# A change to a kernel

A Trainium2 kernel in raw Bass. Each change is traced through the code before it is run; then its result is given, and at the end why.

## The inputs

The reference program's inputs, by name, type and shape:

~~~text
L0_attn_hidden_states: float32 [1, 2048, 128]
L0_attn_Wq: float32 [128, 128]
L0_attn_bq: float32 [128]
L0_attn_Wk: float32 [128, 128]
L0_attn_bk: float32 [128]
L0_attn_Wv: float32 [128, 128]
L0_attn_bv: float32 [128]
L0_attn_Wo: float32 [128, 128]
L0_attn_bo: float32 [128]
L0_attn_rel_W: float32 [3, 256]
L0_attn_rel_b: float32 [3]
L0_attn_logical_bias: float32 [16, 3]
L0_attn_gate_W: float32 [16, 128]
L0_attn_gate_b: float32 [16]
L0_ffn_Wqkv: float32 [6, 128, 3072]
L0_ffn_q_scale: float32 [6, 64]
L0_ffn_k_scale: float32 [6, 64]
L0_ffn_Wo: float32 [6, 1024, 128]
L0_ffn_ln_g: float32 [6, 128]
L0_ffn_ln_b: float32 [6, 128]
L0_ffn_W1: float32 [6, 128, 682]
L0_ffn_b1: float32 [6, 682]
L0_ffn_W2: float32 [6, 341, 128]
L0_ffn_b2: float32 [6, 128]
~~~

## The kernel

This version passes the check below. Parts that the changes do not touch are left out, as marked.

~~~python
from contextlib import ExitStack
import numpy as np
import concourse.bass as bass
from concourse import mybir
ALU = mybir.AluOpType
ACT = mybir.ActivationFunctionType
F32 = mybir.dt.float32
BF16 = mybir.dt.bfloat16
FP16 = mybir.dt.float16
AX = mybir.AxisListType
P = 128
S = 2048
D = 128
NB = S // P
H, HD = 16, 8
HH = H // 2
G = 16
NG = P // G
TERMS = ((0, 0), (0, 1), (0, 2), (1, 0), (1, 1), (2, 0))
GUARD_ROW = len(TERMS) * HD
# ... lines 21 to 23 left out
NT = LAYERS * NB
LH, LD = 16, 64
PAIRS = LH // 2
INNER = LH * LD
WIN = 32
NW = P // WIN
# ... lines 30 to 35 left out
def prepare(nc, io, keep):
    with ExitStack() as ctx:
        sb = lambda n, s, d=F32: ctx.enter_context(nc.sbuf_tensor(n, s, d))
        sem = lambda n: ctx.enter_context(nc.semaphore(n))
        x_in, kst, f, a_col = keep["x_res"], keep["kst"], keep["f"], keep["a_col"]
        ident, tmask, dmask = keep["ident"], keep["tmask"], keep["dmask"]
# ... lines 42 to 66 left out
        kpart = sb("kpart", [P, 3, S], BF16)
        qpart = sb("qpart", [P, 3, S], BF16)
# ... lines 69 to 72 left out
        ones = sb("ones", [3, S], BF16)
# ... lines 74 to 81 left out
        cast = sem("prep_cast")
        gate_x = sem("prep_gate_x")
        rs = sem("prep_rstd")
        picks = sem("prep_picks")
# ... lines 86 to 92 stand in the diff
        W_T, SMALL, XNT, TOK, K_P, F_P, Q_P, V_P, PICK = 0, 1, 2, 6, 7, 11, 19, 23, 27
        GROUPS = 31
# ... lines 95 to 97 left out
        block = ctx.enter_context(nc.Block())
        @block.vector
        def _(dve):
# ... lines 101 to 117 left out
            dve.tensor_copy(smallT[:], bank(SMALL)[:, 0:H + 6]).then_inc(ev_dve, 1)
# ... lines 119 to 164 left out
                dve.tensor_tensor(keep["v9"][:, 4 * c:4 * (c + 1), :, 0:HD],
                                  bank(V_P + c).rearrange("p (b h d) -> p b h d", b=4, h=H),
                                  bv_rows[:].rearrange("p (h d) -> p h d", h=H).unsqueeze(1).broadcast_to([P, 4, H, HD]),
                                  ALU.add).then_inc(ev_dve, 1)
# ... lines 169 to 185 left out
            dve.scalar_tensor_tensor(keep["coef"][:].rearrange("p g h -> p (g h)"), cpart[:, 1, :], tmask[:, 1:2], cfull[:],
                                     ALU.mult, ALU.add)
        @block.scalar
        def _(sc):
# ... lines 190 to 221 left out
        def _(pe):
            def bank(g):
                if g >= 8:
                    sem_, count = evicted[g - 8]
# ... lines 226 to 273 left out
        def _(g):
            g.memset(half[:], -0.5).then_inc(pool, 1)
            g.memset(ones[:], 1.0).then_inc(pool, 1)
            g.wait_ge(v, marks["var"])
            g.tensor_scalar(mv[:, :, 1], mv[:, :, 1], 1e-5, None, ALU.add).then_inc(pool, 1)
            g.wait_ge(pool, 3)
            g.tensor_tensor(rstd[:], mv[:, :, 1], half[:], ALU.pow).then_inc(rs, 1)
            g.wait_ge(row_ld, 16 * ROWS)
            g.wait_ge(v, marks["xn", 3])
            g.tensor_tensor(x_in[:], x_in[:], bo_rows[:].unsqueeze(1).broadcast_to([P, NB, D]), ALU.add).then_inc(bo_done, 1)
        @block.sync
        def _(sp):
# ... lines 286 to 289 left out
            for dst, src in ((ident[:], io["ident"]), (w_nat[:, 1, :], io["Wk"]), (gate_nat[:], io["gate_W"]),
                             (rel_nat[:], io["rel_W"].rearrange("k (a d) -> k a d", a=2))):
                sp.dma_start(dst, src).then_inc(w_ld, 16)
            count = 0
            for dst, src in (
                (rel_b_rows[:], rows(io["rel_b"])), (gate_b_rows[:], rows(io["gate_b"])),
                (lb_rows[:], rows(io["logical_bias"])), (bv_rows[:], rows(io["bv"])), (bo_rows[:], rows(io["bo"])),
                (tmask[:], io["tmask"]), (dmask[:], io["dmask"]),
            ):
# ... lines 299 to 340 stand in the diff
        prob = sb("prob", [P, 2, HH * P])
        colmax = sb("colmax", [P, 2, HH * P])
# ... lines 343 to 352 left out
        guardT = sb("guardT", [2 * 3 * HH // 2, P], BF16)
        outT = sb("outT", [P, 2, P])
# ... lines 355 to 363 stand in the diff
        a_done = sem("a_done")
        a_read = sem("a_read")
# ... lines 366 to 369 left out
        m_done = sem("m_done")
        m_read = sem("m_read")
# ... lines 372 to 380 stand in the diff
        x_first = sem("x_first")
        x_done = sem("x_done")
# ... lines 383 to 399 left out
        p_parts = io["p_parts"]
# ... lines 401 to 407 stand in the diff
            ev = {}
# ... lines 409 to 451 left out
        def _(pe):
# ... lines 453 to 542 left out
            pe.wait_ge(zero_o, 1)
# ... lines 544 to 549 stand in the diff
                relations(psS[:, slot_of("a", a - LEAD)], 0, ul, ja).then_inc(a_done, 1)
# ... lines 551 to 566 left out
        def _(act):
# ... lines 568 to 573 left out
            def clamp(n, q, r, par):
                act.wait_ge(own_done, n // 4 + 1)
                if not (isinstance(n, int) and n < 2):
                    act.wait_ge(x_first, n - 1) if early(n - 2) else act.wait_ge(x_done, n - 1 - FIRST)
                    act.wait_ge(e2_done, n - 1)
                act.activation(top[:, r], f[:, 1, quarter(q)], ACT.Relu, bias=own[:, par, 1:2]).then_inc(u_done, 1)
# ... lines 580 to 584 left out
            def pair_exp(n, r, par):
                act.wait_ge(x_first, n + 1) if early(n) else act.wait_ge(x_done, n + 1 - FIRST)
# ... lines 587 to 593 left out
            def guards(read, ul):
                act.wait_ge(m_read, read)
                par, half = (ul // 2) % 2, ul % 2
                for hp in range(2):
                    r = 64 * hp + GUARD_ROW
                    dst = qst[r:r + 3, par, HH // 2 * half:HH // 2 * (half + 1), :]
                    act.dma_start(dst, guardT[12 * hp:12 * (hp + 1), :]).then_inc(guard_dma, 16)
            def body(it, first=False, last=False):
                for st in range(4 * NB):
# ... lines 603 to 608 left out
                    if opens and o == 0:
                        clamp(n, q, r, par)
                    if closes and o == 2:
                        first_part(n - 1, 1 - r)
                    if opens and o == 2:
# ... lines 614 to 623 stand in the diff
            body(0, first=True)
# ... lines 625 to 628 left out
        def _(pool):
            def copy_own(blk, par):
                src = a_col[:, blk, :] if isinstance(blk, int) else a_col[:, bass.ds(blk, 1), :].rearrange("p a m -> p (a m)")
                if not (isinstance(blk, int) and blk < 2):
                    pool.wait_ge(re_done, (blk - 1) * 4)
                    take_waits(pool, pool_waits)
                pool.tensor_copy(own[:, par, :], src).then_inc(own_done, 1)
# ... lines 636 to 640 left out
            def total(n, r):
                pool.wait_ge(re_done, n + 1)
                pool.wait_ge(rr_done, 4 * n - 4)
                pool.tensor_tensor(tot[:, r], rel[:, r, 0], rel[:, r, 1], ALU.add).then_inc(s1_done, 1)
                pool.wait_ge(s1_done, n + 1 - FIRST)
                pool.wait_ge(e2_done, n + 1)
                pool.tensor_tensor(tot[:, r], tot[:, r], rec[:, r], ALU.add).then_inc(s_done, 1)
            def scaled(n, r):
                pool.wait_ge(rr_done, 4 * n + 4)
                pool.tensor_tensor(rel[:, r], rel[:, r], rec[:, r].unsqueeze(1).broadcast_to([P, 2, QW]), ALU.mult)\
                    .then_inc(pm_done, 1)
            def low_part(n, r):
                pool.wait_ge(hi_done, n + 1)
                pool.tensor_tensor(stage[:, r, :, 1, :], rel[:, r], stage[:, r, :, 0, :], ALU.subtract).then_inc(lo_done, 1)
            def diagonal(block_no, par):
                g0 = block_no * NG
                src = coef[:, g0:g0 + NG, :] if isinstance(g0, int) else coef[:, bass.ds(g0, NG), :]
# ... lines 658 to 668 stand in the diff
                    par = (k + EARLY) // 4 % 2
                    if closes:
                        scaled(n - 1, 1 - r)
                    if opens:
                        pair_args(n, q, r)
                    if closes:
# ... lines 675 to 680 stand in the diff
                        take_waits(pool, pool_waits)
# ... lines 682 to 704 stand in the diff
            body(7, last=True)
        @block.vector
        def _(dve):
            def a_max(a, st, ul, ja):
                dve.wait_ge(a_done, a + 1)
                src, dst = psS[:, slot_of("a", st)].rearrange("p a b -> p (a b)"), colmax[:, ul % 2, :]
                if ja == 0:
                    dve.tensor_copy(dst, src).then_inc(a_read, 1)
                else:
                    dve.wait_ge(a_read, a)
                    dve.tensor_tensor(dst, src, dst, ALU.max).then_inc(a_read, 1)
            def largest(n, q, r, par):
                dve.wait_ge(u_done, n + 1)
                dve.scalar_tensor_tensor(top[:, r], f[:, 0, quarter(q)], own[:, par, 0:1], top[:, r], ALU.add, ALU.max)\
                   .then_inc(top_done, 1)
            def recip(n, r, part):
                if part == 0:
                    dve.wait_ge(s_first, n + 1) if early(n) else dve.wait_ge(s_done, n + 1 - FIRST)
                cols = slice(P * part, P * (part + 1))
                dve.reciprocal(rec[:, r, cols], tot[:, r, cols]).then_inc(rr_done, 1)
            def first_args(n):
                dve.wait_ge(top_done, n + 1)
                if n >= 2:
                    dve.wait_ge(lo_done, n - 1)
                args_of(dve, n, n % 4, n % 2).then_inc(x_first, 1)
            def first_total(n):
                r = n % 2
                dve.wait_ge(re_done, n + 1)
                dve.tensor_tensor(tot[:, r], rel[:, r, 0], rel[:, r, 1], ALU.add).then_inc(s1_first, 1)
# ... lines 734 to 736 left out
            def read_m(kind, n, unit, chain):
# ... lines 738 to 742 left out
                if kind in ("max0", "max1"):
                    u = 1 if kind == "max1" else 0
                    dve.tensor_reduce(rmax[:, 4 * u:4 * u + 4], psM[:].rearrange("p (h j) -> p h j", h=4), AX.X,
                                      ALU.max).then_inc(m_read, 1)
                    if u:
                        dve.wait_ge(m_read, n + 1)
# ... lines 749 to 755 left out
                elif kind == "guard":
                    if not (isinstance(unit, int) and unit < 0):
                        dve.wait_ge(guard_dma, (unit + 1) * 16 * 2)
                    dve.tensor_copy(guardT[:], psM[0:3 * HH, 0:P]).then_inc(m_read, 1)
                elif kind == "out":
                    o = psM[:, 0:2 * P].rearrange("p (h r) -> p h r", r=32)
                    link(dve.reciprocal(rden[:], o[:, :, HD]))
                    half = read_m.half
                    dve.tensor_tensor(heads[:, D // 2 * half:D // 2 * (half + 1)].rearrange("p (h d) -> p h d", d=HD),
                                      o[:, :, 0:HD], rden[:].unsqueeze(2).broadcast_to([P, HH, HD]), ALU.mult)\
                        .then_inc(m_read, 1)
                elif kind == "heads":
# ... lines 768 to 781 stand in the diff
                    for s_, kd in unit_events(w, first, last).items():
# ... lines 783 to 790 left out
            def body(it, first=False, last=False):
                for st in range(4 * NB):
# ... lines 793 to 806 left out
                    if opens and o == 1:
                        largest(n, q, r, (k + EARLY) // 4 % 2)
                    if closes and o == 0:
                        recip(n - 1, 1 - r, 3)
# ... lines 811 to 826 stand in the diff
                        ul, ja = divmod(a, NB)
# ... lines 828 to 846 left out
        def _(sp):
            def queries(block_no, par):
                t0 = block_no * P
                for hp in range(2):
                    src = io["q_stack"].rearrange("r (pair hp) s -> hp r pair s", hp=2)[hp]
                    src = src[:, :, t0:t0 + P] if isinstance(t0, int) else src[:, :, bass.ds(t0, P)]
                    sp.dma_start(qst[64 * hp:64 * hp + GUARD_ROW, par], src).then_inc(q_dma[par], 16)
# ... lines 854 to 878 left out
            def body(it, first=False, last=False):
                for ul in range(4):
                    blk = it * 2 + ul // 2
                    if ul % 2 == 0 and not (first and ul == 0) and not (last and ul == 2):
                        sp.wait_ge(b_done, blk * (2 * NB))
# ... lines 884 to 889 left out
            def local_first():
                hd = LD // 2
                vec = lambda name, lo, n: io[name][0:1, lo:lo + n].rearrange("a f -> (a f)").partition_broadcast(P)
                sp.dma_start(shared["wq0"][:], io["Wqkv"][0, :, 0:INNER]).then_inc(shared["first_dma"], 16)
                sp.dma_start(shared["wk0"][:], io["Wqkv"][0, :, INNER:2 * INNER]).then_inc(shared["first_dma"], 16)
                sp.dma_start(shared["rope01"][:], io["rope"][:, 0:2, :]).then_inc(shared["first_dma"], 16)
                for i, name in enumerate(("q_scale", "k_scale")):
                    for o, lo, w in ((0, 0, LD), (LD, hd, hd), (LD + hd, 0, hd)):
                        sp.dma_start(shared["scale_rows"][:, 0, 2 * LD * i + o:2 * LD * i + o + w], vec(name, lo, w))\
                          .then_inc(shared["first_dma"], 16)
            def store(blk, read):
# ... lines 901 to 907 stand in the diff
                quarter_out(n, n % 4, n % 2, n // 4, n // 4)
# ... lines 909 to 911 left out
                body(it)
# ... lines 913 to 926 stand in the diff
def local_layers(nc, io, shared):
    with ExitStack() as ctx:
        sb = lambda n, s, d=F32: ctx.enter_context(nc.sbuf_tensor(n, s, d))
        sem = lambda n: ctx.enter_context(nc.semaphore(n))
        wqkv = [[shared["wq0"], shared["wk0"], sb("wv0", [P, INNER])], [sb(f"w{i}1", [P, INNER]) for i in "qkv"]]
# ... lines 932 to 935 left out
        b2_rows = sb("b2_rows", [P, 2, D])
# ... lines 937 to 945 stand in the diff
        sq = sb("sq", [P, INNER])
# ... lines 947 to 958 left out
        v2 = sb("v2", [P, 2, NW, 2, PAIRS, LD])
        mx = sb("mx", [P, LH])
        pr = sb("pr", [P, 2, PAIRS, 2, 2 * WIN])
# ... lines 962 to 964 left out
        ot = sb("ot", [P, INNER])
# ... lines 966 to 972 stand in the diff
        half1 = sb("half1", [P, LH])
        xn = sb("xn2", [P, D])
        xnT = sb("xnT2", [P, P])
        gl = sb("gl", [P, 3, P])
# ... lines 977 to 987 stand in the diff
            gelu_done g_done w2_done b2_done xmb_done x3_done v_ready tab_done out_dma""".split()
# ... lines 989 to 994 stand in the diff
        x1b_dma = [sem("x1b_dma0"), sem("x1b_dma1")]
        def load(sp, l, parts=(0, 1, 2)):
            par = l % 2
            vec = lambda name, lo, n: io[name][l:l + 1, lo:lo + n]
            rows = lambda name, lo, n: vec(name, lo, n).rearrange("a f -> (a f)").partition_broadcast(P)
            col = lambda name, lo, n: vec(name, lo, n).rearrange("a f -> f a")
# ... lines 1001 to 1018 left out
            if l == 0:
                sp.dma_start(*wqkv_part(2)).then_inc(v0_dma, 16)
                for dst, src in rest:
                    sp.dma_start(dst, src).then_inc(w0_dma, 16)
# ... lines 1023 to 1046 left out
        LAST = NT - NB
        def has(n):
            return 0 <= n < NT
        with nc.Block() as block:
            @block.tensor
            def _(pe):
# ... lines 1053 to 1067 left out
                for s in STEPS:
# ... lines 1069 to 1150 left out
                    if has(n):
# ... lines 1152 to 1156 left out
                        for i in range(PAIRS):
                            for w in range(NW):
                                last = pe.matmul(o[WIN * w:WIN * (w + 1), P * i:P * (i + 1)], prT[:, i, WIN * w:WIN * (w + 1)],
                                                 v2[:, par, w, :, i, :], start=True, stop=True, skip_group_check=True)
                        last.then_inc(m["pv2_done"], 1)
                    n = s + 1
                    if has(n):
# ... lines 1164 to 1170 stand in the diff
            @block.scalar
            def _(act):
                def copy(dst, src, ready):
                    act.activation(dst, src, ACT.Copy).then_inc(m[ready], 1)
                act.dma_start(mask32[:], io["mask"]).then_inc(m["mask_dma"], 16)
                act.dma_start(rope[:], io["rope"][:, 2:NB, :]).then_inc(rope_dma, 16)
                for s in STEPS:
                    n = s - 1
                    if has(n):
# ... lines 1180 to 1183 left out
                        else:
                            act.wait_ge(m["zero_kT"], 3)
# ... lines 1186 to 1190 left out
                    if has(n):
                        act.wait_ge(m["tq_done"], n + 1)
                        if n > 0:
                            act.wait_ge(m["ssqk_done"], n)
                        act.activation(sq[:], flat[slot["Q", n]], ACT.Square).then_inc(m["sqq_done"], 1)
# ... lines 1196 to 1260 left out
                    if has(n):
                        act.wait_ge(m["xT_done"], n + 1)
                        if n == 0:
                            act.wait_ge(m["zero_kT"], 2)
# ... lines 1265 to 1267 left out
                        carry = zeros[high, :] if n % NB == NB - 1 else psA[high, P - 1:P]
                        act.activation(xsT[high, (n + 1) % 3, 0:1], carry, ACT.Copy).then_inc(m["xT_ready"], 1)
# ... lines 1270 to 1276 stand in the diff
                        pool.wait_ge(m["k_added"], n + 1)
                        pool.wait_ge(m["rn_done"], n + 1)
                        if n > 0:
                            pool.wait_ge(m["kT_done"], n)
                        pool.tensor_tensor(kn[:].rearrange("p (h d) -> p h d", d=LD), k1[:].rearrange("p (h d) -> p h d", d=LD),
                                           rn[:, n % 2, 1, :].unsqueeze(2).broadcast_to([P, LH, LD]), ALU.mult).then_inc(m["kn_done"], 1)
# ... lines 1283 to 1293 left out
                    if has(n):
                        pool.wait_ge(m["tq_done"], n + 1)
                        pool.tensor_tensor(q1[:, n % 2, :], q1[:, n % 2, :], q2[:], ALU.add).then_inc(m["q_added"], 1)
                    n = s + 1
                    if has(n):
# ... lines 1299 to 1301 left out
                        if n > 1:
                            pool.wait_ge(m["tk_done"], n - 1)
                        pool.tensor_tensor(tab[:, n % 2].rearrange("p a b -> p (a b)"),
# ... lines 1305 to 1312 stand in the diff
                        pool.tensor_tensor(k1[:], k1[:], k2[:], ALU.add).then_inc(m["k_added"], 1)
                    if has(n):
                        x = ssq[:].rearrange("p a h -> p (a h)")
                        pool.wait_ge(m["ssqk_done"], n + 1)
# ... lines 1317 to 1329 stand in the diff
                        if n > 0:
                            pool.wait_ge(m["xn_done"], n)
                        pool.tensor_tensor(rstd[:], var[:], half1[:, 0:1], ALU.pow).then_inc(m["rstd_done"], 1)
                    n = s - 6
                    if has(n):
# ... lines 1335 to 1339 left out
                        if n >= LAST:
                            last.then_inc(m["b2_done"], 1)
                            pool.wait_ge(m["b2_done"], n - LAST + 1)
                            pool.wait_ge(x1b_dma[n % 2], ((n - LAST) // 2 + 1) * 16)
# ... lines 1344 to 1346 left out
                    if has(n):
                        x, y, t = ssq[:].rearrange("p a h -> p (a h)"), rn[:, n % 2].rearrange("p a h -> p (a h)"), newton[:]
                        pool.wait_ge(m["root_done"], n + 1)
                        pool.tensor_tensor(t, x, y, ALU.mult).then_inc(m["newton_done"], 1)
                        pool.wait_ge(m["newton_done"], 3 * n + 1)
                        pool.tensor_tensor(t, t, y, ALU.mult).then_inc(m["newton_done"], 1)
                        pool.wait_ge(m["newton_done"], 3 * n + 2)
                        pool.tensor_scalar(t, t, -0.5, 1.5, ALU.mult, ALU.add).then_inc(m["newton_done"], 1)
                        pool.wait_ge(m["newton_done"], 3 * n + 3)
                        pool.tensor_tensor(y, y, t, ALU.mult).then_inc(m["rn_done"], 1)
            @block.vector
            def _(dve):
                def rotate(n, i, q, o1, o2, done):
# ... lines 1360 to 1362 left out
                    tb = lambda row, lo, hi: tab[:, n % 2, row, lo:hi].unsqueeze(1).broadcast_to([P, LH, hi - lo])
                    hd = LD // 2
# ... lines 1365 to 1389 stand in the diff
                        scores = flat[slot["S", n]].rearrange("p (h k) -> p h k", k=2 * WIN)
                        if n > 1:
                            dve.wait_ge(m["pT_done"], n - 1)
                        p = pr[:, n % 2].rearrange("p i a k -> p (i a) k")
                        if n == 0:
                            dve.wait_ge(m["mask_dma"], 16)
                        allowed = mask32[:, 0 if n % NB == 0 else 1, :].unsqueeze(1).broadcast_to([P, LH, 2 * WIN])
                        dve.tensor_tensor(p, scores, allowed, ALU.add).then_inc(m["masked_done"], 1)
# ... lines 1398 to 1402 left out
                    if has(n):
                        dve.wait_ge(m["q_done"], n + 1)
# ... lines 1405 to 1409 left out
                        rotate(n, 0, flat[slot["Q", n]], q1[:, n % 2, :], q2[:], "tq_done")
                    if has(n):
                        dve.wait_ge(m["k_done"], n + 1)
                        if n > 0:
                            dve.wait_ge(m["kn_done"], n)
                        rotate(n, 1, flat[slot["K", n]], k1[:], k2[:], "tk_done")
# ... lines 1416 to 1423 stand in the diff
                        dve.wait_ge(m["sqq_done"], n + 1)
                        if n > 0:
                            dve.wait_ge(m["rn_done"], n)
                        dve.tensor_reduce(ssq[:, 0, :], sq[:].rearrange("p (h d) -> p h d", d=LD), AX.X, ALU.add)\
# ... lines 1428 to 1437 left out
                    if has(n):
                        dve.wait_ge(m["sqk_done"], n + 1)
# ... lines 1440 to 1475 left out
                    if has(n):
# ... lines 1477 to 1480 left out
                        dve.tensor_tensor(ot[:].rearrange("p (h d) -> p h d", d=LD),
                                          flat[slot["O", n]].rearrange("p (h d) -> p h d", d=LD),
                                          rden[:].unsqueeze(2).broadcast_to([P, LH, LD]), ALU.mult).then_inc(m["o_ready"], 1)
                    n = s - 5
                    if has(n):
# ... lines 1486 to 1488 left out
                        for i, (lo, r) in enumerate(FC):
                            last = dve.scalar_tensor_tensor(gT[0:r, i, :], R[slot["h", n]][0:r, 0, P * i:P * (i + 1)],
                                                            b1_cols[0:r, n // NB % 2, i:i + 1], gl[0:r, i, :], ALU.add, ALU.mult)
# ... lines 1492 to 1497 stand in the diff
                for s in range(-1, NT + 7):
                    n = s - 4
                    if has(n):
# ... lines 1501 to 1504 left out
                        done = xs_f_dma[n % 2]
                        sp.dma_start(xs_f[:, n % 2, 0:D // 2], xm[:, b + 1, 0:D // 2]).then_inc(done, 16)
                        sp.dma_start(xs_f[1:P, n % 2, D // 2:D], xm[0:P - 1, b + 1, D // 2:D]).then_inc(done, 16)
                        sp.dma_start(xs_f[0:1, n % 2, D // 2:D], xm[P - 1:P, b, D // 2:D]).then_inc(done, 16)
# ... lines 1509 to 1516 stand in the diff
                        sp.wait_ge(m["x3_done"], n + 1)
                        sp.dma_start(out_rows[:, n % NB, :], xa[:, n % NB, :]).then_inc(m["out_dma"], 16)
                    n = s
                    if has(n):
                        par = n % 2
                        sp.wait_ge(m["v_ready"], n + 1)
                        if n == 0:
                            sp.wait_ge(m["zero_v"], 2)
# ... lines 1525 to 1567 left out
    first = banned | ((np.arange(P) < WIN)[:, None] & (key < 0)[None])
    return {"rope": np.ascontiguousarray(rope),
            "mask": np.stack([np.where(b, f(-1e25), f(0)) for b in (first, banned)], 1).astype(f)}
def program(nc, x, wq, bq, wk, bk, wv, bv, wo, bo, rel_w, rel_b, logical_bias, gate_w, gate_b,
            wqkv, q_scale, k_scale, wo2, ln_g, ln_b, w1, b1, w2, b2, ident, tmask, dmask, rope, mask, out):
    io = {
# ... lines 1574 to 1576 left out
        "W2": w2, "b2": b2, "ident": ident, "tmask": tmask, "dmask": dmask, "rope": rope, "mask": mask, "out": out,
        "q_stack": nc.dram_tensor("q_stack", [GUARD_ROW, H, S], BF16, kind="Internal").ap(),
        "k_parts": nc.dram_tensor("k_parts", [3, HD, H, S], BF16, kind="Internal").ap(),
        "p_parts": nc.dram_tensor("p_parts", [2, 2, 2, P, S], FP16, kind="Internal").ap(),
        "x1": nc.dram_tensor("x1", [S, D], F32, kind="Internal").ap(),
# ... lines 1582 to 1589 stand in the diff
            global_attention(nc, ctx, io, shared)
        local_layers(nc, io, shared)
# ... lines 1592 to 1610 left out
~~~

## The check

Each version is built for the chip and then run in the instruction-level simulator with its race detector on. The run must end, and the outputs must be finite and agree with the reference within bounds. A version can fail by a data race, a semaphore race, a deadlock, NaN or inf, wrong values, a read of memory that it has not written, or a refusal by the build. The simulator fills memory that was never written with NaN and refuses most reads of bytes that still belong to an earlier tile. The race detector takes semaphore waits and drains, with what follows from them, as order. Queue order serves between TensorE's matmuls and transposes, except in the row-tile case below; on another engine it does not order a compute instruction's write after an earlier compute instruction's read, whatever the distance. It also counts as data races, when nothing orders them, two engines on one PSUM bank and 32-partition quadrant, reads included; two matmuls from different row tiles of one tiling mode into one bank and quadrant; and two Pool instructions in which different Q7 cores both read or both write the same 16 partitions, the cores being counted from each operand's start partition. A wait on an engine's compute instruction covers its earlier compute instructions. Most reads of SBUF or PSUM bytes last written under another tensor's name are refused, padding included.

## Change 1, to the kernel above

~~~diff
--- before.py
+++ after.py
@@ -86,7 +86,8 @@
         pool = sem("prep_pool")
         bo_done = sem("prep_bo")
         k_out = sem("prep_k_out")
-        stacks = sem("prep_stacks")
+        q_out = sem("prep_q_out")
+        stacks = keep["stacks"]
         marks = {}
         paired = lambda ap: ap.rearrange("p (half pair hp) -> p half hp pair", half=2, hp=2)
         by_parity = lambda ap: ap.rearrange("p (half hp pair) -> p half hp pair", half=2, hp=2)
@@ -299,42 +300,47 @@
                 sp.dma_start(dst, src).then_inc(row_ld, 16)
                 count += 1
             assert count == ROWS
-            count = 0
             sp.wait_ge(pool, 2)
             for hp in range(2):
                 r = 64 * hp + GUARD_ROW
-                sp.dma_start(kst[r:r + 3], ones[:].unsqueeze(1).broadcast_to([3, H // 2, S])).then_inc(stacks, 16)
-                count += 1
-            sp.wait_ge(cast, 1)
-            sp.dma_start(io["k_parts"][0].rearrange("d h s -> h d s"), kpart[:, 0, :]).then_inc(k_out, 16)
-            sp.wait_ge(cast, 2)
-            sp.dma_start(io["k_parts"][1].rearrange("d h s -> h d s"), kpart[:, 1, :]).then_inc(k_out, 16)
-            sp.wait_ge(v, marks["k_low"])
-            sp.dma_start(io["k_parts"][2].rearrange("d h s -> h d s"), kpart[:, 2, :]).then_inc(k_out, 16)
-            sp.wait_ge(k_out, 16 * 3)
-            for pairs in range(2):
+                sp.dma_start(kst[r:r + 3], ones[:].unsqueeze(1).broadcast_to([3, H // 2, S])).then_inc(stacks[0], 16)
+            def keys_out(part):
+                sp.dma_start(io["k_parts"][part].rearrange("d h s -> h d s"), kpart[:, part, :]).then_inc(k_out, 16)
+            def queries_out(t):
+                dst = io["q_stack"][HD * t:HD * (t + 1)].rearrange("d h s -> h d s")
+                sp.dma_start(dst, qpart[:, TERMS[t][0], :]).then_inc(q_out, 16)
+            def keys_in(pairs):
                 pr = slice(H // 4 * pairs, H // 4 * (pairs + 1))
                 for t, parts in ((0, 3), (3, 2), (5, 1)):
                     for hp in range(2):
                         r = 64 * hp + HD * t
                         src = io["k_parts"][0:parts].rearrange("b d (pair hp) s -> hp (b d) pair s", hp=2)[hp]
-                        sp.dma_start(kst[r:r + HD * parts, pr, :], src[:, pr, :]).then_inc(stacks, 16)
-                        count += 1
-                if pairs == 0:
-                    sp.wait_ge(cast, 4)
-                    sp.wait_ge(v, marks["q_low"])
-                    for t, (qa, _) in enumerate(TERMS):
-                        dst = io["q_stack"][HD * t:HD * (t + 1)].rearrange("d h s -> h d s")
-                        sp.dma_start(dst, qpart[:, qa, :]).then_inc(stacks, 16)
-                        count += 1
-            sp.wait_ge(stacks, 16 * count)
+                        sp.dma_start(kst[r:r + HD * parts, pr, :], src[:, pr, :]).then_inc(stacks[pairs], 16)
+            sp.wait_ge(cast, 1)
+            keys_out(0)
+            sp.wait_ge(cast, 2)
+            keys_out(1)
+            sp.wait_ge(v, marks["k_low"])
+            keys_out(2)
+            sp.wait_ge(cast, 3)
+            for t in range(3):
+                queries_out(t)
+            sp.wait_ge(k_out, 16 * 3)
+            keys_in(0)
+            sp.wait_ge(cast, 4)
+            queries_out(3)
+            queries_out(4)
+            sp.wait_ge(v, marks["q_low"])
+            queries_out(5)
+            keys_in(1)
+            sp.wait_ge(q_out, 16 * len(TERMS))
 ROWS = 7
 WEIGHTS = 9
 def attention(nc, io, keep, shared):
     with ExitStack() as ctx:
         sb = lambda n, s, d=F32: ctx.enter_context(nc.sbuf_tensor(n, s, d))
         sem = lambda n: ctx.enter_context(nc.semaphore(n))
-        kst, qst, v9, coef = keep["kst"], keep["qst"], keep["v9"], keep["coef"]
+        kst, qst, v9, coef, stacks = keep["kst"], keep["qst"], keep["v9"], keep["coef"], keep["stacks"]
         f, a_col, x_res, woT, ident, dmask = keep["f"], keep["a_col"], keep["x_res"], keep["woT"], keep["ident"], keep["dmask"]
         pst = sb("pst", [P, 2, NG, S], FP16)
         diag = sb("diag", [P, 2, NG, H, G], BF16)
@@ -355,9 +361,7 @@
         rden = sb("rden", [P, HH])
         heads = sb("heads", [P, D])
         headsT = sb("headsT", [P, D])
-        mv16, rs16, x1_dma = keep["mv16"], keep["rs16"], keep["x1_dma"]
-        bn1 = sb("bn1", [P, 6])
-        minus_half = sb("minus_half", [P, 1])
+        x1 = sb("x1_sb", [P, D])
         psS = ctx.enter_context(nc.psum_tensor("psS", [P, 3, 2, 512], F32))
         psO = ctx.enter_context(nc.psum_tensor("psO", [P, 512], F32))
         psM = ctx.enter_context(nc.psum_tensor("psM", [P, 512], F32))
@@ -372,9 +376,7 @@
         dch = sem("att_dve_chain")
         guard_in = sem("guard_in")
         guard_dma = sem("guard_dma")
-        ln_st = sem("ln_st")
-        ln_done = sem("ln_done")
-        ln_root = sem("ln_root")
+        x1_dma = sem("x1_dma")
         own_done = sem("own_done")
         u_done = sem("u_done")
         top_done = sem("top_done")
@@ -401,7 +403,7 @@
         QD = 2
         PO = 1
         PI = 8
-        FIRST = 3
+        FIRST = 4
         EARLY = 7
         LAG = 3
         def unit_events(ul, first, last):
@@ -544,6 +546,10 @@
             held = tiles(True, False)
             for a in range(LEAD):
                 ul, ja = divmod(a, NB)
+                if a == 0:
+                    pe.wait_ge(stacks[0], 16 * (2 + 6))
+                if a == NB:
+                    pe.wait_ge(stacks[1], 16 * 6)
                 wait_a(ul, ja, 0)
                 wait_slot(0, held["a", a - LEAD])
                 queries_keys(psS[:, slot_of("a", a - LEAD)], 0, ul, ja, GUARD_ROW)
@@ -614,10 +620,13 @@
                         third(n, r)
                     if opens and o == 3:
                         pair_exp(n, r, par)
+            clamp(0, 0, 0, 0)
+            clamp(1, 1, 1, 0)
             for n in range(EARLY):
-                clamp(n, n % 4, n % 2, n // 4)
                 third(n, n % 2)
                 pair_exp(n, n % 2, n // 4)
+                if n + 2 < EARLY:
+                    clamp(n + 2, (n + 2) % 4, n % 2, (n + 2) // 4)
                 if n >= 1:
                     first_part(n - 1, (n - 1) % 2)
             guards(3, 0)
@@ -658,11 +667,6 @@
                 pool.tensor_tensor(diag[:, par].rearrange("p g h i -> p (g h) i"),
                                    src.rearrange("p g h -> p (g h)").unsqueeze(2).broadcast_to([P, NG * H, G]),
                                    dmask[:].unsqueeze(1).broadcast_to([P, NG * H, G]), ALU.mult).then_inc(diag_done, 1)
-            def root(blk):
-                pool.wait_ge(ln_done, blk + 1)
-                pool.tensor_scalar(mv16[:, blk, 1:2], mv16[:, blk, 1:2], 1e-5, None, ALU.add).then_inc(ln_root, 1)
-                pool.wait_ge(ln_root, 2 * blk + 2)
-                pool.tensor_tensor(rs16[:, blk:blk + 1], mv16[:, blk, 1:2], minus_half[:], ALU.pow).then_inc(ln_root, 1)
             def body(it, first=False, last=False):
                 for k in range(8):
                     _, _, n, q, r, opens, closes = windows(it, 8 * k, last)
@@ -675,6 +679,8 @@
                         low_part(n - 1, 1 - r)
                     if opens:
                         total(n, r)
+                    if first and k == 0:
+                        diagonal(1, 1)
                     if k % 4 == 0 and not (first and k == 0) and not (last and k == 4):
                         blk = it * 2 + k // 4
                         pool.wait_ge(b_done, blk * (2 * NB))
@@ -682,23 +688,18 @@
                         diagonal(blk + 1, (k // 4 + 1) % 2)
                     if k % 4 == 0 and not last:
                         copy_own(it * 2 + 2 + k // 4, k // 4 % 2)
-                    if k % 4 == 1 and not (first and k == 1):
-                        root(it * 2 + k // 4 - 1)
-            pool.memset(minus_half[:], -0.5).then_inc(ln_root, 1)
             copy_own(0, 0)
             copy_own(1, 1)
             diagonal(0, 0)
             for n in range(EARLY):
+                if n >= 1:
+                    scaled(n - 1, (n - 1) % 2)
                 if n >= FIRST:
                     pair_args(n, n % 4, n % 2)
                 if n >= 1:
-                    scaled(n - 1, (n - 1) % 2)
+                    low_part(n - 1, (n - 1) % 2)
                 if n >= FIRST:
                     total(n, n % 2)
-                if n >= 1:
-                    low_part(n - 1, (n - 1) % 2)
-                if n == 2:
-                    diagonal(1, 1)
             body(0, first=True)
             for it in range(1, 7):
                 body(it)
@@ -768,14 +769,10 @@
                     dve.tensor_copy(headsT[:], psM[:, 0:P]).then_inc(m_read, 1)
                 else:
                     blk = (unit - 1) // 2
-                    dve.tensor_tensor(x_res[:, blk, :], psM[:, 0:D], x_res[:, blk, :], ALU.add).then_inc(m_read, 1)
-                    if blk < NB - 1:
-                        dve.wait_ge(m_read, n + 1)
-                        if blk > 0:
-                            dve.wait_ge(ln_done, blk)
-                        dve.bn_stats(bn1[:], x_res[:, blk, :]).then_inc(ln_st, 1)
-                        dve.wait_ge(ln_st, blk + 1)
-                        dve.bn_aggr(mv16[:, blk, :], bn1[:]).then_inc(ln_done, 1)
+                    xr = x_res[:, blk, :] if isinstance(blk, int) else x_res[:, bass.ds(blk, 1), :].rearrange("p a d -> p (a d)")
+                    if not (isinstance(blk, int) and blk == 0):
+                        dve.wait_ge(x1_dma, blk * 16)
+                    dve.tensor_tensor(x1[:], psM[:, 0:D], xr, ALU.add).then_inc(m_read, 1)
             def chain_before(it, ul, step, first, last):
                 n = 5 if first else it * 24 + 4
                 for w in range(ul + 1):
@@ -811,16 +808,21 @@
                     if opens and o >= 5:
                         recip(n, r, o - 5)
             dve.memset(psO[:], 0.0).then_inc(zero_o, 1)
+            largest(0, 0, 0, 0)
+            first_args(0)
+            largest(1, 1, 1, 0)
             for n in range(LEAD // 4 + LAG):
-                if n < EARLY:
-                    largest(n, n % 4, n % 2, n // 4)
-                if n < FIRST:
+                if 1 <= n < FIRST:
                     first_args(n)
-                for part in range(4):
-                    if 1 <= n and (n < EARLY or n == EARLY and part < 3):
-                        recip(n - 1, (n - 1) % 2, part)
                 if n < FIRST:
                     first_total(n)
+                for part in range(4):
+                    if n < FIRST:
+                        recip(n, n % 2, part)
+                    elif FIRST < n and (n < EARLY or n == EARLY and part < 3):
+                        recip(n - 1, (n - 1) % 2, part)
+                if n + 2 < EARLY:
+                    largest(n + 2, (n + 2) % 4, n % 2, (n + 2) // 4)
                 for part in range(4):
                     a = 4 * (n - LAG) + part
                     if 0 <= a < LEAD:
@@ -901,7 +903,8 @@
                 sp.wait_ge(m_read, read)
                 take_waits(sp, sp_waits)
                 dst = io["x1"].rearrange("(b p) d -> p b d", p=P)
-                sp.dma_start(dst[:, blk, :], x_res[:, blk, :]).then_inc(x1_dma, 16)
+                dst = dst[:, blk, :] if isinstance(blk, int) else dst[:, bass.ds(blk, 1), :].rearrange("p a d -> p (a d)")
+                sp.dma_start(dst, x1[:]).then_inc(x1_dma, 16)
             queries(0, 0)
             queries(1, 1)
             for n in range(EARLY - 1):
@@ -913,14 +916,15 @@
             local_first()
             body(7, last=True)
             store(NB - 1, 20 * 7 + 20 - 3 + 3)
+            sp.wait_ge(x1_dma, 16 * NB)
 def global_attention(nc, ctx, io, shared):
     sb = lambda n, s, d=F32: ctx.enter_context(nc.sbuf_tensor(n, s, d))
     keep = {
-        "x_res": shared["xm"][:, 1:NB + 1, :], "ident": shared["ident"], "mv16": shared["mv16"], "rs16": shared["rs16"],
-        "x1_dma": shared["x1_dma"], "tmask": sb("tmask", [P, 2]),
+        "x_res": sb("x_res", [P, NB, D]), "ident": shared["ident"], "tmask": sb("tmask", [P, 2]),
         "dmask": sb("dmask", [P, G]), "kst": sb("kst", [P, H // 2, S], BF16), "qst": sb("qst", [P, 2, H // 2, P], BF16),
         "v9": sb("v9", [P, NB, H, HD + 1]), "coef": sb("coef", [P, P, H], BF16), "f": sb("f", [P, 2, S]),
         "a_col": sb("a_col", [P, NB, 2]), "woT": sb("woT", [P, D]),
+        "stacks": [ctx.enter_context(nc.semaphore(f"stacks{i}")) for i in range(2)],
     }
     prepare(nc, io, keep)
     attention(nc, io, keep, shared)
@@ -937,9 +941,10 @@
         ln_cols = sb("ln_cols", [P, 2, 2])
         scale_rows, rope01, first_dma = shared["scale_rows"], shared["rope01"], shared["first_dma"]
         xa = sb("xa", [P, NB, D])
-        xm, ident, mv16, rs16, x1_dma = (shared[n] for n in ("xm", "ident", "mv16", "rs16", "x1_dma"))
+        xm = sb("xm", [P, NB + 1, D])
         rope = sb("rope", [P, NB - 2, 4 * LD])
         mask32 = sb("mask32", [P, 2, 2 * WIN])
+        ident = shared["ident"]
         xsT = sb("xsT", [P, 3, P])
         zeros = sb("zeros", [P, 1])
         tab = sb("tab", [P, 2, 4, LD])
@@ -966,7 +971,6 @@
         otT = sb("otT", [P, PAIRS, P])
         xs_f = sb("xs_f", [P, 2, D])
         bn = sb("bn2", [P, 6])
-        bn15 = sb("bn15", [P, 6])
         mv = sb("mv2", [P, 2])
         var = sb("var", [P, 1])
         rstd = sb("rstd2", [P, 1])
@@ -977,11 +981,14 @@
         gT = sb("gT", [P, 3, P])
         xmb = sb("xmb", [P, D])
         x1b = sb("x1b", [P, 2, D])
+        bn16 = sb("bn16", [P, NB, 6])
+        mv16 = sb("mv16", [P, NB, 2])
+        rs16 = sb("rs16", [P, NB])
         R = [ctx.enter_context(nc.psum_tensor(f"R{i}", [P, 2, 512], F32)) for i in range(3)]
         flat = [r[:].rearrange("p a b -> p (a b)") for r in R]
         psA = ctx.enter_context(nc.psum_tensor("psA", [P, 512], F32))
         psB = ctx.enter_context(nc.psum_tensor("psB", [P, 512], F32))
-        names = """mask_dma masks_ready xa_ready zero_kT zero_v ln15 w_dma xT_done xT_ready q_done k_done v_done sqq_done sqk_done tq_done tk_done
+        names = """mask_dma xa_ready zero_kT zero_v moments roots w_dma xT_done xT_ready q_done k_done v_done sqq_done sqk_done tq_done tk_done
             ssqq_done ssqk_done clamp_done log_done root_done newton_done rn_done q_added k_added kn_done qT_done kT_done qT_ready
             kT_ready s_done masked_done mx_done sub_done scaled_done exp_done sum_done rden_done pT_done pT_ready pv2_done o_ready
             oT_done oT_ready wo_done x2_done st_done lnv_done eps_done rstd_done xn_done xnT_done xnT_ready h_done
@@ -989,6 +996,7 @@
         m = {n: sem(n) for n in names}
         v0_dma = sem("v0_dma")
         w0_dma = sem("w0_dma")
+        xm_dma = [sem(f"xm_dma{i}") for i in range(2)]
         rope_dma = sem("rope_dma")
         v2_dma = [sem("v2_dma0"), sem("v2_dma1")]
         xs_f_dma = [sem("xs_f_dma0"), sem("xs_f_dma1")]
@@ -1164,7 +1172,7 @@
                         if n >= NB:
                             pe.wait_ge(m["x3_done"], n - NB + 1)
                         else:
-                            pe.wait_ge(m["xa_ready"], n + 1)
+                            pe.wait_ge(m["xa_ready"], min(n, 2) + 1)
                         if n > 4:
                             pe.wait_ge(m["x2_done"], n - 4)
                         pe.transpose(psA[:, 0:P], xa[:, n % NB, :], ident[:]).then_inc(m["xT_done"], 1)
@@ -1270,7 +1278,14 @@
                     act.preload_act_table_set("natural_log_exp_and_others")
             @block.gpsimd
             def _(pool):
-                pool.memset(half1[:], -0.5).then_inc(m["ln15"], 1)
+                def roots(lo, hi, done):
+                    pool.wait_ge(m["moments"], done + 1)
+                    pool.tensor_scalar(mv16[:, lo:hi, 1], mv16[:, lo:hi, 1], 1e-5, None, ALU.add).then_inc(m["roots"], 1)
+                    pool.wait_ge(m["roots"], done + 2)
+                    pool.tensor_tensor(rs16[:, lo:hi], mv16[:, lo:hi, 1], half1[:, 0:hi - lo], ALU.pow).then_inc(m["roots"], 1)
+                pool.memset(half1[:], -0.5).then_inc(m["roots"], 1)
+                pool.memset(v2[:, 0], 0.0).then_inc(m["zero_v"], 1)
+                roots(0, 2, 1)
                 for s in STEPS:
                     n = s - 1
                     if has(n):
@@ -1305,8 +1320,9 @@
                                            rope01[:, n % NB, :] if n % NB < 2 else rope[:, n % NB - 2, :],
                                            scale_rows[:, n // NB % 2, :], ALU.mult).then_inc(m["tab_done"], 1)
                         if n == 0:
+                            roots(2, NB, 3)
                             pool.memset(vs[:, 1, :], 0.0).then_inc(m["zero_v"], 1)
-                            pool.memset(v2[:], 0.0).then_inc(m["zero_v"], 1)
+                            pool.memset(v2[:, 1], 0.0).then_inc(m["zero_v"], 1)
                     n = s
                     if has(n):
                         pool.wait_ge(m["tk_done"], n + 1)
@@ -1317,13 +1333,6 @@
                         pool.tensor_scalar(x, x, 1e-24, None, ALU.max).then_inc(m["clamp_done"], 1)
                     n = s - 4
                     if has(n):
-                        if n == 0:
-                            pool.wait_ge(m["ln15"], 3)
-                            pool.tensor_scalar(mv16[:, NB - 1, 1:2], mv16[:, NB - 1, 1:2], 1e-5, None, ALU.add)\
-                                .then_inc(m["ln15"], 1)
-                            pool.wait_ge(m["ln15"], 4)
-                            pool.tensor_tensor(rs16[:, NB - 1:NB], mv16[:, NB - 1, 1:2], half1[:, 0:1], ALU.pow)\
-                                .then_inc(m["ln15"], 1)
                         pool.wait_ge(m["lnv_done"], n + 1)
                         pool.tensor_scalar(var[:], mv[:, 1:2], 1e-5, None, ALU.add).then_inc(m["eps_done"], 1)
                         pool.wait_ge(m["eps_done"], n + 1)
@@ -1365,25 +1374,29 @@
                     dve.tensor_tensor(o1, q, tb(2 * i, 0, LD), ALU.mult)
                     dve.tensor_tensor(o2[:, :, 0:hd], q[:, :, hd:LD], tb(2 * i + 1, 0, hd), ALU.mult)
                     dve.tensor_tensor(o2[:, :, hd:LD], q[:, :, 0:hd], tb(2 * i + 1, hd, LD), ALU.mult).then_inc(m[done], 1)
-                def normed(b):
-                    dve.tensor_scalar(xa[:, b, :], xm[:, b + 1, :], mv16[:, b, 0:1], rs16[:, b:b + 1], ALU.subtract, ALU.mult)\
-                       .then_inc(m["xa_ready"], 1)
+                def moments(lo, hi, done):
+                    dve.wait_ge(xm_dma[0 if lo == 0 else 1], 16)
+                    for b in range(lo, hi):
+                        last = dve.bn_stats(bn16[:, b, :], xm[:, b + 1, :])
+                    last.then_inc(m["moments"], 1)
+                    dve.wait_ge(m["moments"], done + 1)
+                    for b in range(lo, hi):
+                        last = dve.bn_aggr(mv16[:, b, :], bn16[:, b, :])
+                    last.then_inc(m["moments"], 1)
                 dve.memset(xsT[:], 0.0).then_inc(m["zero_kT"], 1)
                 dve.memset(zeros[:], 0.0).then_inc(m["zero_kT"], 1)
-                normed(0)
-                normed(1)
                 dve.memset(xm[:, 0, :], 0.0)
                 dve.memset(kT[:], 0.0).then_inc(m["zero_kT"], 1)
+                moments(0, 2, 0)
+                dve.wait_ge(m["roots"], 3)
+                for b in range(2):
+                    dve.tensor_scalar(xa[:, b, :], xm[:, b + 1, :], mv16[:, b, 0:1], rs16[:, b:b + 1], ALU.subtract, ALU.mult)                       .then_inc(m["xa_ready"], 1)
+                moments(2, NB, 2)
+                dve.wait_ge(m["roots"], 5)
+                for b in range(2, NB):
+                    last = dve.tensor_scalar(xa[:, b, :], xm[:, b + 1, :], mv16[:, b, 0:1], rs16[:, b:b + 1], ALU.subtract, ALU.mult)
+                last.then_inc(m["xa_ready"], 1)
                 for s in STEPS:
-                    n = s + 2
-                    if s >= 0 and n < NB:
-                        if n == NB - 1:
-                            dve.wait_ge(m["ln15"], 5)
-                        normed(n)
-                    if s == 0:
-                        dve.bn_stats(bn15[:], xm[:, NB, :]).then_inc(m["ln15"], 1)
-                        dve.wait_ge(m["ln15"], 2)
-                        dve.bn_aggr(mv16[:, NB - 1, :], bn15[:]).then_inc(m["ln15"], 1)
                     n = s - 2
                     if has(n):
                         dve.wait_ge(m["s_done"], n + 1)
@@ -1416,8 +1429,6 @@
                     n = s - 4
                     if has(n):
                         dve.wait_ge(m["wo_done"], n + 1)
-                        if n == 0:
-                            dve.wait_ge(x1_dma, 16 * NB)
                         dve.tensor_tensor(xm[:, n % NB + 1, :], psA[:, 0:D], xa[:, n % NB, :], ALU.add).then_inc(m["x2_done"], 1)
                     n = s
                     if has(n):
@@ -1492,6 +1503,9 @@
                         last.then_inc(m["g_done"], 1)
             @block.sync
             def _(sp):
+                xm_rows = io["x1"].rearrange("(b p) d -> p b d", p=P)
+                sp.dma_start(xm[:, 1:3, :], xm_rows[:, 0:2, :]).then_inc(xm_dma[0], 16)
+                sp.dma_start(xm[:, 3:NB + 1, :], xm_rows[:, 2:NB, :]).then_inc(xm_dma[1], 16)
                 load(sp, 0)
                 x_rows = io["x1"].rearrange("(b p) d -> p b d", p=P)
                 out_rows = io["out"].rearrange("a (b p) d -> p (a b) d", p=P)
@@ -1509,8 +1523,6 @@
                     if has(n) and n >= LAST:
                         if n >= LAST + 2:
                             sp.wait_ge(m["xmb_done"], n - 1)
-                        if n == LAST:
-                            sp.wait_ge(x1_dma, 16 * NB)
                         sp.dma_start(x1b[:, n % 2, :], x_rows[:, n % NB, :]).then_inc(x1b_dma[n % 2], 16)
                     n = s - 7
                     if has(n) and n >= LAST:
@@ -1582,8 +1594,7 @@
     }
     with ExitStack() as outer:
         sb = lambda n, s, d=F32: outer.enter_context(nc.sbuf_tensor(n, s, d))
-        shared = {"xm": sb("xm", [P, NB + 1, D]), "ident": sb("ident", [P, P]), "mv16": sb("mv16", [P, NB, 2]),
-                  "rs16": sb("rs16", [P, NB]), "x1_dma": outer.enter_context(nc.semaphore("x1_dma")),
+        shared = {"ident": sb("ident", [P, P]),
                   "wq0": sb("wq0", [P, INNER]), "wk0": sb("wk0", [P, INNER]), "scale_rows": sb("scale_rows", [P, 2, 4 * LD]),
                   "rope01": sb("rope01", [P, 2, 4 * LD]), "first_dma": outer.enter_context(nc.semaphore("first_dma"))}
         with ExitStack() as ctx:
~~~

### Trace

1. The hunks in order.
- Prepare semaphores: `prep_stacks` becomes `q_out` plus a kept list `stacks`.
- SP in prepare: key and query DMAs are reordered; the tail waits on `q_out`.
- Attention buffers: `x1` [P, D] replaces `bn1` and `minus_half`; `x1_dma` becomes local; the `ln_*` semaphores go.
- `FIRST` goes from 3 to 4.
- PE lead: waits on `stacks[0]` at a = 0 and on `stacks[1]` at a = NB.
- ACT lead: `clamp` runs two quarters ahead.
- Pool: `root` goes; `diagonal(1, 1)` moves into the first body; the lead is reordered.
- DVE in attention: the residual sum goes to `x1`; the lead is reordered.
- SP in attention: `store` sends `x1`, with a final wait on `x1_dma`.
- Keep: `x_res` becomes its own tensor, and two semaphores are added.
- Local layers: `xm`, `bn16`, `mv16`, `rs16` are local; `moments`, `roots`, `xm_dma` are new; the moments and roots of x1 blocks 0 to 14 move here (block 15's were here already), on DVE and Pool, and SP loads x1; the `xa_ready` wait changes.
- Shared: `xm`, `mv16`, `rs16`, `x1_dma` go.

2. Stack counts. `stacks[0]` receives two DMAs of `ones` and six of `keys_in(0)`, so 16 * 8 = 128, and PE waits for `16 * (2 + 6)` = 128. `stacks[1]` receives six, 96, and PE waits for 96. `keys_in(0)` fills pairs 0 to 3. The indexing `HH // 2 * half` in `guards` gives half 0 those pairs and half 1 pairs 4 to 7, so unit 1 (a from 16) needs the second load. Both counts close on these waits.

3. Does the end of prepare leave a DMA reading a freed tensor? `kpart` reads are covered by `sp.wait_ge(k_out, 16 * 3)` and `qpart` reads by `sp.wait_ge(q_out, 16 * len(TERMS))`, six DMAs. `keys_in` moves DRAM to the kept `kst`. The two DMAs out of `ones` are now waited for only by PE at a = 0, in attention. The Trainium skill's DMA page says completion is not FIFO per issuing engine, so a later DMA of SP does not in every case prove these finished. Whether a new tensor over those bytes is written before an order from PE arrives depends on addresses in left-out lines. This stays a possible race, not a proven one.

4. Lead loop with FIRST = 4, taking `early(n)` as n < FIRST (its definition is left out). DVE runs `largest(0)`, `first_args(0)`, `largest(1)`. At n = 0, `first_total(0)` needs `re_done` 1, from ACT's `pair_exp(0)`, which waits `x_first` 1, already issued. ACT's `clamp(2)` follows with `x_first` >= 1 and `e2_done` >= 1, and DVE's `largest(2)` needs `u_done` 3 from it. At n = 2, `first_args(2)` needs `lo_done` 1: Pool's n = 1 runs `scaled(0)` (`rr_done` 4 from DVE's n = 0) and then `low_part(0)`, after ACT's `first_part(0)` at n = 1. At n = 3, `lo_done` 2 follows in the same way. No cycle is seen in the printed waits.

5. The handover at n = 4. Pool does `scaled(3)` (`rr_done` 16, DVE n = 3), `pair_args(4)`, `low_part(3)`, `total(4)` with `rr_done` >= 12 and `s1_done` >= 1. ACT's `pair_exp(4)` waits `x_done` >= 1. DVE skips `recip` at n = 4, does `recip(4)` at n = 5 on `s_done` >= 1, `recip(5)` at 6, and three parts of `recip(6)` at 7; body does part 3. The total is four parts for each of seven quarters, none doubled.

6. Is the write of `tot[:, r]` by `first_total(2)` ordered after the read in `recip(0)`? `re_done` 3 comes from `pair_exp(2)`, which waited `x_first` 3, an increment of a DVE instruction after `recip(0)`. It closes there. For `top`, `clamp(n)` waits both the arguments and `e2_done` of n - 2, so its reuse is ordered too.

7. `x1` reuse: for blk = 1 DVE waits `x1_dma` 16, the store of block 0; for blk = 15 it waits 240. The store reads after `m_read`. SP's last `sp.wait_ge(x1_dma, 16 * NB)` waits 256 from 16 stores, before local layers read `io["x1"]`. The exact positions of the stores in `body` are left out. `diagonal(1, 1)` still precedes `diagonal(2, 0)` at k = 4, so the order of `diag_done` is kept.

8. Local moments on DVE. `moments(0, 2, 0)` waits `xm_dma[0]` 16, the DMA into `xm[:, 1:3, :]`. The last `bn_stats` takes `moments` to 1; the wait is `done + 1` = 1; the last `bn_aggr` takes it to 2. `moments(2, NB, 2)` would take it to 3, wait 3, then reach 4. These counts close.

9. Local roots on Pool. `pool.memset(half1[:], -0.5).then_inc(m["roots"], 1)` makes `roots` 1. The `v2[:, 0]` memset increments `zero_v` only. `roots(0, 2, 1)` first waits `moments` >= 2, which step 8 supplies. Then `tensor_scalar(...).then_inc(m["roots"], 1)` makes `roots` 2. The next line is `pool.wait_ge(m["roots"], done + 2)` with done = 1, so it asks for 3.

10. Can anything else supply the third increment? `roots` is a name introduced by this diff, so all its uses are in printed added lines. The increments are the memset, the `tensor_scalar` and the `pow`. The `pow` that would make 3 stands behind the wait on the same Pool queue. The second call, `roots(2, NB, 3)`, comes later on Pool too. DVE only waits on `roots`: `dve.wait_ge(m["roots"], 3)` and 5. The consumers agree with a memset plus two increments per call (3, then 5), so those thresholds are reachable only if the inner wait asks for no more than `done + 1`, that is 2 and 4. As written it asks for 3 while the value stays at 2.

11. The consequence: Pool stops before the first `pow`; DVE stops at `roots` >= 3, so `xa_ready` never rises; PE stops at its `xa_ready` wait for block 0. SP's initial loads do not touch `roots`. The block cannot finish under any schedule.

12. The remaining local places. `xa_ready` rises once for blocks 0 and 1 each and once for 2 to 15, matching `min(n, 2) + 1`. `zero_v` reaches 3 instead of 2, counting `v2[:, 0]`, `vs`, `v2[:, 1]`; the printed SP wait at n = 0 asks for 2, which covers `v2[:, 0]` and the `vs` slot. Growth of `bn16` is 384 bytes, small.

13. Ranking: the self-wait in `roots(0, 2, 1)` is certain on every schedule. The unwaited read of `ones` lies earlier in the program but is only possible, resting on unseen addresses. The forecast is a hang at the start of the local layers, with Pool waiting for its own later increment.

Verdict before the run: it deadlocks (chance of passing: 3 in 100).

### Result

The version deadlocked.

~~~text
DeadlockException: Deadlock detected!
simulate(): machine quiescent with 31 timeline(s) still parked — deadlock:
  core 0 I-38939: parked on SemWait { wait: SyncWait { sync_type: semaphore, id: 165, ant_name: Some("xa_ready"), wait_mode: sem_ge_imm, wait_value: Some(1), wait_reg: None }, receive_overhead_ns: 29 }
  core 0 I-53261: parked on SemWait { wait: SyncWait { sync_type: semaphore, id: 171, ant_name: Some("xT_done"), wait_mode: sem_ge_imm, wait_value: Some(1), wait_reg: None }, receive_overhead_ns: 4 }
  core 0 I-57298: parked on SemWait { wait: SyncWait { sync_type: semaphore, id: 169, ant_name: Some("roots"), wait_mode: sem_ge_imm, wait_value: Some(3), wait_reg: None }, receive_overhead_ns: 35 }
[cut]
~~~

## Trying a fix

Steps 9 to 11 found it: `roots` is parked at 3, the value that both Pool's inner wait and DVE's wait ask for, with `xa_ready` and `xT_done` starved at 1; the rest is cut. Asking `done + 1` gives 2 and 4. Two nearby waits are also completed: `zero_v` and `stacks[0]`.

~~~diff
--- before.py
+++ after.py
@@ -327,4 +327,5 @@
                 queries_out(t)
             sp.wait_ge(k_out, 16 * 3)
+            sp.wait_ge(stacks[0], 16 * 2)
             keys_in(0)
             sp.wait_ge(cast, 4)
@@ -1282,5 +1283,5 @@
                     pool.wait_ge(m["moments"], done + 1)
                     pool.tensor_scalar(mv16[:, lo:hi, 1], mv16[:, lo:hi, 1], 1e-5, None, ALU.add).then_inc(m["roots"], 1)
-                    pool.wait_ge(m["roots"], done + 2)
+                    pool.wait_ge(m["roots"], done + 1)
                     pool.tensor_tensor(rs16[:, lo:hi], mv16[:, lo:hi, 1], half1[:, 0:hi - lo], ALU.pow).then_inc(m["roots"], 1)
                 pool.memset(half1[:], -0.5).then_inc(m["roots"], 1)
@@ -1534,5 +1535,5 @@
                         sp.wait_ge(m["v_ready"], n + 1)
                         if n == 0:
-                            sp.wait_ge(m["zero_v"], 2)
+                            sp.wait_ge(m["zero_v"], 3)
                         if n > 1:
                             sp.wait_ge(m["pv2_done"], n - 1)
~~~

`roots` now runs 1, 2, 3, 4, 5, and each `pow` waits only for increments already issued, so Pool and DVE proceed. `zero_v` reaches 3 without needing SP, which covers the memset of `v2[:, 1]`. The two `ones` DMAs finish before `keys_in(0)` adds to `stacks[0]`, and the total of 128 stays. The remaining risk is a race or a count in left-out lines that the deadlock hid, such as another `zero_v` wait or a buffer reused in the lead. Chance of passing: 72 in 100.

The patched version passed the check.

The run confirms that the kernel ends within bounds with all three hunks; no chip ran it. By the count, asking `roots` for `done + 1` cures the deadlock, since the other two hunks only add or raise a wait. The other two rest on guesses at left-out orders and addresses, and SP's first copies to `v2` now wait for `v2[:, 1]`. "also completed" is wrong for `stacks[0]`: SP had no such wait. "parked at 3" and "starved at 1" name the values that the waits ask for: by the count `roots` stands at 2 and `xa_ready` and `xT_done` at 0. "without needing SP" is false: `roots(2, NB, 3)` needs SP's `xm_dma[1]` load.

## Why change 1 failed

The deciding rule comes from the code: a wait is never met when every increment that could still meet it stands behind it on the same queue.

Before the change, each inner wait asked for the count that its own `tensor_scalar` left, as in `pool.wait_ge(ln_root, 2 * blk + 2)` after the memset's first increment.

A chip would hang too (not run); the Trainium skill's hang page lists unsatisfiable semaphore waits as a cause.

The trace in hindsight. Steps 9 and 10 decided it, and step 11 gave the parked waits on `roots` and `xa_ready`.

Step 3 left a possible race on the read of `ones`, resting on left-out addresses. The patched version makes SP wait for those two DMAs, so its pass does not settle whether the race was there. In the same way it asks `zero_v` for 3, so its pass does not test the count of 2 that step 12 accepted.

Step 4 assumed the meaning of `early(n)` and relied on left-out increments. Step 7 left the store positions unseen. The patched version keeps these lines unchanged, so its pass settles them for the checker.

To carry over. When a helper takes a base count for a semaphore, count every increment from the first one and compare each inner wait with the value reached before it on the same queue, checking it against the other engine's thresholds.
